# A change to a kernel

A Trainium2 kernel in raw Bass. Each change is traced through the code before it is run; then its result is given, and at the end why.

## The inputs

The reference program's inputs, by name, type and shape:

~~~text
x: float32 [6250, 256]
src: int32 [106250]
dst: int32 [106250]
L0_gnn_W1: float32 [256, 256]
L0_gnn_b1: float32 [256]
L0_gnn_W2: float32 [256, 256]
L0_gnn_b2: float32 [256]
L0_mix_Wq: float32 [256, 256]
L0_mix_Wkv: float32 [512, 256]
L0_mix_Wproj: float32 [256, 256]
L0_mix_bproj: float32 [256]
L0_ffn_router_w: float32 [32, 256]
L0_ffn_router_b: float32 [32]
L0_ffn_W1: float32 [32, 256, 64]
L0_ffn_b1: float32 [32, 64]
L0_ffn_W2: float32 [32, 64, 256]
L0_ffn_b2: float32 [32, 256]
~~~

## The kernel

This version passes the check below. Parts that the changes do not touch are left out, as marked.

~~~python
from contextlib import ExitStack
import concourse.bass as bass
from concourse import mybir
ALU = mybir.AluOpType
ACT = mybir.ActivationFunctionType
F32 = mybir.dt.float32
I32 = mybir.dt.int32
U32 = mybir.dt.uint32
N, D = 6250, 256
NB, NS = 125, 50
E = 106250
GC = 18
NG = 49
GE = 128 * GC
EC = NG * GC
FC = 16
FG = 52
FE = 128 * FC
EF = FG * FC
ROW = 10
ER = E // 128
NR = ER // ROW
NR2 = NR + 1
CUTS = (0, 4, 12, NG)
LATE = 5
AT_ONCE = 16
BY_STEP = 5
PEEL = 16
NI = NS // 2
NW = NI * GC
QP = (NG + 1) // 2
RING = 8
TAIL = QP % RING
DH = 32
NE, H = 32, 64
YW = 2 * D + 2
W1_AT = -(-NE * (D + 1) // YW)
FIRST = 14080
FREE = FIRST // YW
PG = 80
CH = PG // 2
XR = D + 4
C_MEAN, C_VAR, C_RSTD, C_ID = D, D + 1, D + 2, D + 3
C_EXP = C_VAR
NOBODY = 1 << 20
XB = 8
WL = 7
BEHIND = 4288
AHEAD = 1
EARLY = 6
G = NS // 2
PASS = 5
UN = 8
EPS = 1e-5
BF16 = mybir.dt.bfloat16
F32R = mybir.dt.float32r
def wait(eng, sem, value):
    if isinstance(value, int) and value <= 0:
        return
    eng.wait_ge(sem, value)
def run(eng, n, stages, peel=4):
    run_mixed(eng, [(lag, n, work) for lag, work in stages], peel)
def run_mixed(eng, stages, peel, once={}):
    turns = (min(lag + n for lag, n, _ in stages) - peel) // 2
    def static(step):
        for lag, n, work in stages:
            if 0 <= step - lag < n:
                work(step - lag, (step - lag) % 2)
        if step in once:
            once[step]()
    assert all(not peel <= step < peel + 2 * turns for step in once)
    assert peel >= max(lag for lag, _, _ in stages) + 2
    for step in range(peel):
        static(step)
    with eng.Fori(0, turns) as i:
        for u in range(peel, peel + 2):
            for lag, n, work in stages:
                work(i * 2 + (u - lag), (u - lag) % 2)
    for step in range(peel + 2 * turns, max(lag + n for lag, n, _ in stages)):
        static(step)
def of_pair(work):
    def both(s, par):
        if par:
            work(s)
    return both
def run8(eng, n, stages):
    lag = max(l for l, _ in stages)
    def static(step):
        for l, work in stages:
            if 0 <= step - l < n:
                work(step - l, (step - l) % XB, (step - l) // XB)
# ... lines 92 to 99 left out
def ring(q):
    return q % RING if q < QP - TAIL else RING + q - (QP - TAIL)
def place_of(q):
    return 2 if q == QP - 1 else q % 2
def of_step(q):
    return range(min(2, NG - 2 * q))
def gps_layer(nc, x, src, dst, pairs, wkv, wyz, wq, wproj, bias3, rw, rb, w1, w2, out):
    y_table = nc.dram_tensor("y_table", [N, 2 * D], F32).ap()
    tokens_in = nc.dram_tensor("tokens_in", [PG * 128, XR], F32).ap()
    with ExitStack() as ctx:
        def sb(name, shape, dt=F32):
            return ctx.enter_context(nc.sbuf_tensor(name, shape, dt))
        def sem(name):
            return ctx.enter_context(nc.semaphore(name))
        ps = ctx.enter_context(nc.psum_tensor("ps", [128, 8, 512], F32))
        x_sb = sb("x_sb", [NB, NS, XR])
        routed = sb("routed", [128, 2, NI, NG])
        ident = sb("ident", [128, 128])
# ... lines 118 to 127 left out
        def rt(name, shape, dt=F32):
            return routing.enter_context(nc.sbuf_tensor(name, shape, dt))[:]
# ... lines 130 to 142 left out
        before = rt("before", [128, 128], BF16)
# ... lines 144 to 178 left out
        def pb(name, shape, dt=F32):
            return phase.enter_context(nc.sbuf_tensor(name, shape, dt))[:]
        prep = ExitStack()
        def prep_buffer(name, dt=F32):
            return prep.enter_context(nc.sbuf_tensor(name, [128, EC], dt))
        dst_rows = prep.enter_context(nc.sbuf_tensor("dst_rows", [128, ER], I32))
        row_i = prep.enter_context(nc.sbuf_tensor("row_i", [128, NR], I32))
        below = prep.enter_context(nc.sbuf_tensor("below", [128, NG * NR2], BF16))[:].rearrange("p (w k) -> p w k", w=NG)
        prep.enter_context(nc.sbuf_tensor("first_queries", [128, 512], F32))
        ends = prep.enter_context(nc.sbuf_tensor("ends", [128, 2 * EC], I32))[:].rearrange("p (e k) -> p e k", k=2)
# ... lines 189 to 192 left out
        w_raw = prep.enter_context(nc.sbuf_tensor("w_raw", [128, 2, 2, 2 * D], F32))
        wq_raw = prep.enter_context(nc.sbuf_tensor("wq_raw", [128, 2, D], F32))
# ... lines 195 to 204 left out
        wkv_h, wkv_l, wyz_h, wyz_l = (first.enter_context(nc.sbuf_tensor(n, [128, 2, 2 * D], F32R))[:]
                                      for n in ("wkv_h", "wkv_l", "wyz_h", "wyz_l"))
        wq_h, wq_l = (first.enter_context(nc.sbuf_tensor(n, [128, 2, D], F32R))[:] for n in ("wq_h", "wq_l"))
# ... lines 208 to 268 left out
        phase.close()
        s_in, s_w, s_id, s_c = sem("s_in"), sem("s_w"), sem("s_id"), sem("s_c")
        v_bias, v_st, v_ag, v_rs, a_xn = sem("v_bias"), sem("v_st"), sem("v_ag"), sem("v_rs"), sem("a_xn")
        p_b, pe_tr, pe_kv, pe_yz = sem("p_b"), sem("pe_tr"), sem("pe_kv"), sem("pe_yz")
        a_kx, p_kf, a_v, a_y, v_base, pe_cx = (sem(n) for n in (
            "a_kx", "p_kf", "a_v", "a_y", "v_base", "pe_cx"))
        v_cx, v_bd, pe_ct, v_ct, pe_m, v_m = (sem(n) for n in (
            "v_cx", "v_bd", "pe_ct", "v_ct", "pe_m", "v_m"))
        pe_q, a_ql, a_qp, a_qx, p_qf, pe_ks, v_ks, v_pr, v_rd = (sem(n) for n in (
            "pe_q", "a_ql", "a_qp", "a_qx", "p_qf", "pe_ks", "v_ks", "v_pr", "v_rd"))
        v_mx, v_rc, v_qs, pe_qt, a_qt, pe_at, v_at, a_nm, a_less, s_in0 = (sem(n) for n in (
            "v_mx", "v_rc", "v_qs", "pe_qt", "a_qt", "pe_at", "v_at", "a_nm", "a_less", "s_in0"))
        s_e, p_ix, v_sub, v_oh, pe_e, v_agg = (sem(n) for n in (
            "s_e", "p_ix", "v_sub", "v_oh", "pe_e", "v_agg"))
        g_in = [sem(f"g_in{k}") for k in range(UN)]
        p_ve, a_kp = sem("p_ve"), sem("a_kp")
        s_rt, s_ew, f_st, f_ag, f_mean, f_rs, f_xf, f_tr, f_xt, f_lg, f_lb = (sem(n) for n in (
            "s_rt", "s_ew", "f_st", "f_ag", "f_mean", "f_rs", "f_xf", "f_tr", "f_xt", "f_lg", "f_lb"))
        z_out, f_top, f_oe, pe_rank, f_pg, f_up, f_slot, p_eid, v_tok = (sem(n) for n in (
            "z_out", "f_top", "f_oe", "pe_rank", "f_pg", "f_up", "f_slot", "p_eid", "v_tok"))
        p_k, p_w, sc_out, f_nx, pe_xs, a_xs, a_wx, pe_hid, v_hid, pe_ys, v_ys = (sem(n) for n in (
            "p_k", "p_w", "sc_out", "f_nx", "pe_xs", "a_xs", "a_wx", "pe_hid", "v_hid", "pe_ys", "v_ys"))
        xs_in = [sem(f"xs_in{k}") for k in range(XB)]
        o_out = [sem(f"o_out{k}") for k in range(XB)]
        alone_a, alone_v, alone_gp = sem("alone_a"), sem("alone_v"), sem("alone_gp")
        r_ld, r_pad, r_v, pe_rows, r_fit, pe_fit = (sem(n) for n in (
            "r_ld", "r_pad", "r_v", "pe_rows", "r_fit", "pe_fit"))
        r_rows, r_start = sem("r_rows"), sem("r_start")
        r_win = [sem(f"r_win{k}") for k in range(3)]
        r_oh, r_pre, pe_rk, r_prod, r_r, r_ohr, v_val, pe_rt, a_rv, r_ready = (sem(n) for n in (
            "r_oh", "r_pre", "pe_rk", "r_prod", "r_r", "r_ohr", "v_val", "pe_rt", "a_rv", "r_ready"))
        a_hi, v_lo, v_o, pe_a, a_cn, pe_d, v_cm, v_cr, v_ev, x1_ready = (sem(n) for n in (
            "a_hi", "v_lo", "v_o", "pe_a", "a_cn", "pe_d", "v_cm", "v_cr", "v_ev", "x1_ready"))
        v_cols = sem("v_cols")
        p_one, b_rc, b_x1, q_c = sem("p_one"), sem("b_rc"), sem("b_x1"), sem("q_c")
        s_wr, a_wh, p_wl, v_xl, a_rl, a_xh, r_prep = (sem(n) for n in (
            "s_wr", "a_wh", "p_wl", "v_xl", "a_rl", "a_xh", "r_prep"))
        y_out = [sem(f"y_out{k}") for k in range(2)]
        w_in = g_in + [sem(f"w_in{k}") for k in range(-(-NG // WL) - UN)]
        x_v = x.rearrange("(b s) d -> b s d", s=NS)
        y_v = y_table.rearrange("(b s) d -> b s d", s=NS)
        in_v = tokens_in.rearrange("(t p) d -> p t d", p=128)
        BANK = (0, 1, 7)
        HALVES = ((0, 112), (112, NB))
        block = ctx.enter_context(nc.Block())
        def load_edges(eng, t_src, t_dst, done):
            last = E - (FG - 1) * FE
            rows = last // FC
            for t, w in ((t_src, src), (t_dst, dst)):
                eng.dma_start(t[:, 0:(FG - 1) * FC].rearrange("p (g c) -> p g c", c=FC),
                              w[0:(FG - 1) * FE].rearrange("(g p c) -> p g c", p=128, c=FC)).then_inc(done, 16)
                eng.dma_start(t[0:rows, (FG - 1) * FC:EF],
                              w[(FG - 1) * FE:(FG - 1) * FE + rows * FC].rearrange("(p c) -> p c", c=FC)).then_inc(done, 16)
                eng.dma_start(t[rows:rows + 1, (FG - 1) * FC:(FG - 1) * FC + last - rows * FC],
                              w[(FG - 1) * FE + rows * FC:E].rearrange("(p c) -> p c", p=1)).then_inc(done, 16)
        @block.sync
        def _(sp):
            def load_window(w, begin):
                sp.dma_start(ends[:, w * GC:(w + 1) * GC], pairs[bass.ds(begin, GE), :].rearrange("(p c) k -> p c k", c=GC)
                             ).then_inc(r_win[sum(w >= c for c in CUTS[1:])], 16)
            sp.dma_start(dst_rows[:], dst[0:128 * ER].rearrange("(p c) -> p c", c=ER)).then_inc(r_ld, 16)
            for a, b in HALVES:
                sp.dma_start(x_sb[a:b, 0:EARLY, 0:D], x_v[a:b, 0:EARLY]).then_inc(s_in0, 16)
            load_window(0, 0)
            sp.wait_ge(r_start, 1)
            def load_windows(w0, w1):
                for w in range(w0, w1):
                    load_window(w, sp.value_load(starts[0:1, w:w + 1], min_val=0, max_val=E - GE))
            def load_rest():
                sp.dma_start(bias_sb[:], bias3.rearrange("a d -> () a d").to_broadcast([128, 3, D])).then_inc(s_w, 16)
                sp.dma_start(wp_sb[:], wproj.rearrange("(c p) o -> p c o", p=128)).then_inc(s_w, 16)
                sp.dma_start(rw_sb[:], rw.rearrange("(c p) o -> p c o", p=128)).then_inc(s_rt, 16)
                sp.dma_start(rb_sb[:], rb.rearrange("n -> () n").to_broadcast([128, NE])).then_inc(s_rt, 16)
            load_windows(1, AT_ONCE)
            def store_y(s, par):
                sp.wait_ge(a_hi, s + 1)
                sp.wait_ge(v_lo, s + 1)
                sp.dma_start(y_v[:, bass.ds(s, 1), :], yt[:, par:par + 1, :].bitcast(F32)).then_inc(y_out[par], 16)
            def more_windows(k):
                return lambda: load_windows(AT_ONCE + k * BY_STEP, min(AT_ONCE + (k + 1) * BY_STEP, NG))
            turns = -(-(NG - AT_ONCE) // BY_STEP)
            run_mixed(sp, [(0, NS, store_y)], turns + 1, {**{k: more_windows(k) for k in range(turns)}, turns: load_rest})
            for k in range(2):
                sp.wait_ge(y_out[k], 16 * NS // 2)
# ... lines 353 to 358 left out
                sp.wait_ge(pe_d, (NI - 1) * QP + (W1_AT + 1) // 2)
            with sp.If(fast == 0):
                sp.wait_ge(x1_ready, 1)
            sp.dma_start(w2_sb, w2).then_inc(s_ew, 16)
            with sp.If(fast == 1):
                sp.wait_ge(pe_d, (NI - 1) * QP + (W1_AT * YW + 2 * NE * H) // (2 * YW) + 1)
            sp.dma_start(w1_sb, w1).then_inc(s_ew, 16)
            def load(c, k, r):
                wait(sp, o_out[k], r * 32)
                sp.dma_start(xs[:, k], in_v[:, bass.ds(c * 2, 2)]).then_inc(xs_in[k], 16)
            sp.wait_ge(sc_out, 16 * NS)
            run8(sp, CH, [(0, load)])
            for k in range(XB):
                sp.wait_ge(o_out[k], 32 * (CH // XB))
        @block.gpsimd
        def _(gp):
            gp.memset(row_w[:], 1000.0).then_inc(r_pad, 1)
            gp.iota(iota_w[:], [[1, NG], [0, 2]], base=0, channel_multiplier=0, allow_small_or_imprecise_dtypes=True).then_inc(r_pad, 1)
            gp.memset(ones_f[:], 1.0).then_inc(r_pad, 1)
            gp.memset(ident[:], 0.0).then_inc(q_c, 1)
            gp.memset(ident_b[:], 0.0).then_inc(q_c, 1)
            gp.memset(before[:], 1.0).then_inc(q_c, 1)
            gp.memset(restart[:], 1.0).then_inc(q_c, 1)
            gp.memset(mhalf[:], -0.5).then_inc(q_c, 1)
            gp.memset(nobody[:], 0.0).then_inc(q_c, 1)
            for a, b in HALVES:
                gp.dma_start(x_sb[a:b, EARLY:NS, 0:D], x_v[a:b, EARLY:NS]).then_inc(s_in, 16)
            gp.wait_ge(q_c, 6)
            for m in (ident, ident_b):
                gp.affine_select(out=m[:], in_=m[:], compare_op=ALU.not_equal, fill=1.0, base=0,
                                 pattern=[[-1, 128]], channel_multiplier=1).then_inc(q_c, 1)
            gp.affine_select(out=before[:], in_=before[:], compare_op=ALU.is_gt, fill=0.0, base=0,
                             pattern=[[1, 128]], channel_multiplier=-1).then_inc(q_c, 1)
            gp.memset(restart[:].rearrange("p (i c) -> p i c", c=GC)[:, :, 0:1], 0.0).then_inc(q_c, 1)
            for t, pattern, base, mult in ((iota_b, [[1, 256]], 1, 0), (iota_r, [[1, 128], [0, 2]], 0, 0),
                                           (iota_i, [[1, NI], [0, GC]], -NI, 0), (base_f, [[128, NG]], -1, 0)):
                gp.iota(t[:], pattern, base=base, channel_multiplier=mult, allow_small_or_imprecise_dtypes=True).then_inc(q_c, 1)
            gp.memset(nobody[:, C_ID:C_ID + 1].bitcast(I32), NOBODY).then_inc(q_c, 1)
            gp.iota(x_sb[:, :, C_ID:C_ID + 1].bitcast(I32), [[1, NS], [0, 1]], base=0, channel_multiplier=NS).then_inc(q_c, 1)
            gp.memset(hm0[:], 1.0).then_inc(s_id, 1)
            gp.memset(vv[:], 1.0).then_inc(s_id, 1)
            gp.wait_ge(s_id, 2)
            gp.affine_select(out=hm0[:].rearrange("p (a b) -> p a b", b=DH), in_=hm0[:].rearrange("p (a b) -> p a b", b=DH),
                             compare_op=ALU.is_ge, fill=0.0, base=0,
                             pattern=[[-DH, 128 // DH], [0, DH]], channel_multiplier=1).then_inc(s_id, 1)
            gp.wait_ge(s_id, 3)
            gp.affine_select(out=hmask[:].rearrange("p (a b) -> p a b", b=DH), in_=hm0[:].rearrange("p (a b) -> p a b", b=DH),
                             compare_op=ALU.is_ge, fill=0.0, base=DH - 1,
                             pattern=[[DH, 128 // DH], [0, DH]], channel_multiplier=-1).then_inc(s_id, 1)
            def root1(s):
                gp.wait_ge(v_ag, s + 1)
                wait(gp, v_rs, s - 1)
                gp.sem_inc(alone_gp, 1)
                gp.tensor_scalar(ve[:], mv[:, :, 1:2].rearrange("p t a -> p (t a)"), EPS, None, ALU.add).then_inc(p_ve, 2)
                gp.wait_ge(p_ve, s + 1)
                wait(gp, a_xn, s - 1)
                gp.tensor_tensor(rs[:], ve[:], mhalf[0:NB].to_broadcast([NB, 2]), ALU.pow).then_inc(v_rs, 2)
            def add_root(s, par):
                gp.wait_ge(a_y, s + 1)
                gp.wait_ge(a_xn, s + 1)
                gp.tensor_tensor(x_sb[:, s, 0:D], x_sb[:, s, 0:D], z[:, par], ALU.add).then_inc(v_base, 1)
            def add_keys(s, par):
                gp.wait_ge(a_kp, s + 1)
                gp.wait_ge(a_kx, s + 1)
                gp.tensor_tensor(kf[:, par], kf[:, par], kx[:, par], ALU.add).then_inc(p_kf, 1)
            def add_exponents(s, par):
                gp.wait_ge(a_qx, s + 1)
                gp.wait_ge(a_qp, s + 1)
                gp.tensor_tensor(qf_all[:, s, :], qf_all[:, s, :], qx[:, par], ALU.add).then_inc(p_qf, 1)
            def low_weights():
                for k, (h, l, w) in enumerate(((wkv_h, wkv_l, w_raw[:, 0]), (wyz_h, wyz_l, w_raw[:, 1]), (wq_h, wq_l, wq_raw[:]))):
                    gp.wait_ge(a_wh, k + 1)
                    gp.tensor_tensor(l, w, h.bitcast(F32), ALU.subtract).then_inc(p_wl, 1)
            low_weights()
            run_mixed(gp, [(AHEAD, NS, of_pair(root1)), (AHEAD + 4, NS, add_keys), (AHEAD + 4, NS, add_root), (AHEAD + 4, NS, add_exponents)], PEEL)
            gp.wait_ge(s_w, 32)
            gp.tensor_tensor(biast, bias_sb[:, 0], bias_sb[:, 1], ALU.add).then_inc(v_bias, 1)
            gp.wait_ge(v_bias, 1)
            gp.tensor_tensor(bias[:], biast, bias_sb[:, 2], ALU.add).then_inc(v_bias, 1)
            gp.wait_ge(v_bias, 2)
            for k in range(2):
                gp.wait_ge(y_out[k], 16 * NS // 2)
            gp.wait_ge(r_fit, 1)
            def windows(k):
                a, b = k * WL, min(k * WL + WL, NG)
                whole = min(b, N // 128)
                gp.dma_start(yy[:, a:whole, 0:2 * D], y_table[a * 128:whole * 128].rearrange("(w p) d -> p w d", p=128)).then_inc(w_in[k], 16)
                if b > whole:
                    gp.dma_start(yy[0:N - whole * 128, whole, 0:2 * D], y_table[whole * 128:N]).then_inc(w_in[k], 16)
            gp.wait_ge(v_base, NS)
            gp.wait_ge(pe_cx, NS)
            gp.wait_ge(p_qf, NS)
            gp.wait_ge(a_rv, NG)
            fast = gp.value_load(fits[0:1, 0:1], min_val=0, max_val=1)
            with gp.If(fast == 1):
                gp.memset(yy[:, 0:FREE, 2 * D:YW].bitcast(F32), 1.0).then_inc(p_one, 1)
                for k in range(-(-NG // WL)):
                    b = min(k * WL + WL, NG)
                    wait(gp, v_qs, min(-(-(b * YW - FIRST) // (2 * D)), G))
                    if b == NG:
                        gp.memset(yy[:, NG - 1, :].bitcast(F32), 0.0).then_inc(p_one, 1)
# ... lines 460 to 462 left out
            def add_bias(g):
                pair = x_sb[:, g * 2:g * 2 + 2, 0:D]
                gp.tensor_tensor(pair, pair, bias[0:NB].rearrange("p (a d) -> p a d", a=1).to_broadcast([NB, 2, D]), ALU.add).then_inc(p_b, 1)
            gp.wait_ge(v_at, G)
# ... lines 467 to 475 left out
            with gp.If(fast == 0):
# ... lines 477 to 501 left out
                STEPS = EF // UN
# ... lines 503 to 508 left out
            def root(g):
                for t in range(2):
                    s = g * 2 + t
                    gp.wait_ge(f_mean, g + 1)
                    gp.sem_inc(alone_gp, 1)
                    gp.tensor_scalar(fve[:, t:t + 1], x_sb[:, s, C_VAR:C_VAR + 1], EPS, None, ALU.add).then_inc(p_ve, 1)
                    gp.wait_ge(p_ve, s + 1 + NS)
                    gp.tensor_tensor(x_sb[:, s, C_RSTD:C_RSTD + 1], fve[:, t:t + 1], mhalf[0:NB], ALU.pow).then_inc(f_rs, 1)
            def expert_ids(g):
                gp.wait_ge(f_top, g * 4 + 4)
                gp.tensor_scalar(x_sb[:, g * 2:g * 2 + 2, C_EXP].bitcast(I32), best, -1.0, float(NE), ALU.mult, ALU.add).then_inc(p_eid, 1)
            def send(g):
                gp.wait_ge(f_slot, g + 1)
                gp.wait_ge(p_eid, g + 1)
                gp.wait_ge(f_rs, g * 2 + 2)
                for s in range(g * 2, g * 2 + 2):
                    gp.sem_inc(alone_gp, 1)
                    gp.indirect_dma_start(tokens_in, bass.IndirectOffsetOnAxis(ap=slot_u[:, s:s + 1], axis=0), x_sb[:, s, :], None).then_inc(sc_out, 16)
            gp.wait_ge(z_out, 32)
            for g in range(G):
# ... lines 529 to 539 left out
            def put(c, k, r):
                gp.wait_ge(v_ys, c + 1)
                for t in range(2):
                    gp.sem_inc(alone_gp, 1)
                    gp.indirect_dma_start(out, bass.IndirectOffsetOnAxis(ap=xs[:, k, t, C_ID:C_ID + 1].bitcast(U32), axis=0),
                                          ys[:, k, t, :], None, bounds_check=N - 1, oob_is_err=False).then_inc(o_out[k], 16)
            run8(gp, CH, [(0, put)])
        @block.scalar
        def _(act):
            def store_slots(g, par):
                act.wait_ge(pe_rt, g + 1)
                act.copy(routed[:, :, :, bass.ds(g, 1)].rearrange("p k i a -> p k (i a)"),
                         ps[:, 7, 0:2 * NI].rearrange("p (k i) -> p k i", k=2)).then_inc(a_rv, 1)
            def less_mean(s):
                act.wait_ge(v_ag, s + 1)
                wait(act, a_nm, s - 1)
                act.activation(less[:], mv[:, :, 0:1].rearrange("p t a -> p (t a)"), ACT.Copy, scale=-1.0).then_inc(a_less, 2)
            def norm(s):
                act.wait_ge(v_rs, s + 1)
                act.wait_ge(a_less, s + 1)
                wait(act, a_xn, s - 1)
                for t in range(2):
                    act.activation(nm[:, t:t + 1], less[:, t:t + 1], ACT.Copy, scale=rs[:, t:t + 1]).then_inc(a_nm, 1)
                wait(act, pe_tr, s - 1)
                act.wait_ge(a_nm, s + 1)
                for t in range(2):
                    act.activation(xn[:, t], x_sb[:, s - 1 + t, 0:D], ACT.Identity, bias=nm[:, t:t + 1], scale=rs[:, t:t + 1]).then_inc(a_xn, 1)
            def xt_high(s, par):
                act.wait_ge(pe_tr, s + 1)
                wait(act, pe_yz, s - 1)
                act.copy(xt_h[:, par], ps[:, 0, 0:250].rearrange("p (c n) -> p c n", c=2)).then_inc(a_xh, 1)
            def kv_act(s, par):
# ... lines 572 to 580 left out
                act.activation(qx[:, par], ps[0:NB, 0, 256:512], ACT.Relu, scale=-1.0).then_inc(a_ql, 1)
                if isinstance(s, int) and s == 0:
                    act.wait_ge(r_prep, 1)
                    act.wait_ge(p_wl, 3)
                if isinstance(s, int) and s == 11:
                    act.wait_ge(r_prep, 2)
                act.activation(qf_all[:, s, :], ps[0:NB, 0, 256:512], ACT.Relu).then_inc(a_qp, 1)
# ... lines 588 to 591 left out
                act.wait_ge(pe_yz, s + 1)
                if isinstance(s, int):
                    wait(act, y_out[par], s // 2 * 16)
                else:
# ... lines 596 to 605 left out
            act.wait_ge(s_id, 4)
            run_mixed(act, [(AHEAD + 1, NS, of_pair(norm)), (LATE + 2, NG, store_slots), (AHEAD + 3, NS, kv_act), (AHEAD + 2, NS, xt_high),
                            (AHEAD, NS, of_pair(less_mean))], PEEL)
            def keep_turned(g, par):
                act.wait_ge(pe_qt, g + 1)
                wait(act, pe_at, g - 1)
                act.copy(qsT[:, par].rearrange("p c n -> p (c n)"), ps[:, 2 + par, 0:500]).then_inc(a_qt, 1)
# ... lines 613 to 615 left out
            def counts(n, par):
                act.wait_ge(pe_a, n + 1)
                wait(act, pe_d, n - 1)
                act.copy(cnt_T[par][:].rearrange("p t h n -> p (t h n)"), ps[:, BANK[par], 0:(256 if par == 2 else 512)]).then_inc(a_cn, 1)
            def tokens(g):
                act.wait_ge(f_tr, g + 1)
                wait(act, f_lg, g)
                act.copy(xfT.rearrange("p c n -> p (c n)"), ps[:, 4, 0:500]).then_inc(f_xt, 1)
# ... lines 624 to 626 left out
                def block_counts(i):
                    for q in range(QP):
                        counts(i * QP + q, place_of(q))
                        if q == 15:
                            tokens(i - 1)
# ... lines 632 to 639 left out
            def pick(c, k, r):
                act.wait_ge(xs_in[k], r * 16 + 16)
                wait(act, pe_ys, c - 3)
                act.sem_inc(alone_a, 1)
                for t in range(2):
                    e = act.value_load(xs[0:1, k, t, C_EXP:C_EXP + 1].bitcast(I32), min_val=0, max_val=NE - 1)
                    act.copy(w1_x[:, k % 4 * 2 + t], w1_sb[:, :, bass.ds(e, 1), :].rearrange("p c e h -> p c (e h)"))
                    act.copy(w2_x[:, k % 4 * 2 + t], w2_sb[:, bass.ds(e, 1), :].rearrange("p e d -> p (e d)")).then_inc(a_wx, 1)
            def turned(c, k, r):
                act.wait_ge(pe_xs, c + 1)
                wait(act, pe_hid, c - 1)
                act.copy(xsT[:, k % 2].rearrange("p t c n -> p (t c n)"), ps[:, k % 2, :]).then_inc(a_xs, 1)
# ... lines 652 to 655 left out
        def _(pe):
            def fit():
                pe.wait_ge(r_ready, 1)
                pe.matmul(ps[0:1, 5, 0:2], ones_f[:, 0:1], good[:, 0:2], start=True, stop=True).then_inc(pe_fit, 1)
# ... lines 660 to 663 left out
            def ranks(g, par):
                pe.wait_ge(r_pre, g + 1)
                wait(pe, r_prod, g)
                total = pre[par][:].rearrange("p (i c) -> p i c", c=GC)[:, :, GC - 1:GC].to_broadcast([128, NI, GC])
                pe.matmul(ps[:, 1, 0:NW], before[:], total, start=True, stop=False)
                pe.matmul(ps[:, 1, 0:NW], ident_b[:], pre[par][:], start=False, stop=True).then_inc(pe_rk, 1)
            def route(g, par):
                pe.wait_ge(r_ohr, g + 1)
                pe.wait_ge(v_val, g + 1)
                wait(pe, a_rv, g)
                for c in range(GC):
                    mm = pe.matmul(ps[:, 7, 0:2 * NI], ohr[par][:, c // 2, :, c % 2], vals[par][:, :, :, c].rearrange("p k i -> p (k i)"),
                                   start=(c == 0), stop=(c == GC - 1))
                mm.then_inc(pe_rt, 1)
            def tr(s, par):
                pe.wait_ge(a_xn, s + 1)
                wait(pe, v_xl, s)
                wait(pe, a_qp, s)
                for c in range(2):
                    mm = pe.transpose(ps[:, 0, c * NB:(c + 1) * NB], xn[:, par, c * 128:(c + 1) * 128], ident[0:NB, 0:NB])
                mm.then_inc(pe_tr, 1)
            def project(out, par, w_h, w_l):
                for n, (t, w) in enumerate(((xt_h, w_h), (xt_h, w_l), (xt_l, w_h))):
                    for c in range(2):
                        mm = pe.matmul(out, t[:, par, c, :], w[:, c, :], start=(n == 0 and c == 0), stop=(n == 2 and c == 1))
                return mm
            def kvyz(s, par):
                pe.wait_ge(a_xh, s + 1)
                pe.wait_ge(v_xl, s + 1)
                if isinstance(s, int) and s == 0:
                    pe.wait_ge(p_wl, 3)
                wait(pe, a_kp, s - 1)
# ... lines 696 to 702 left out
            def context(s, par):
                pe.wait_ge(p_kf, s + 1)
                pe.wait_ge(a_v, s + 1)
                if isinstance(s, int) and s == 0:
                    pe.wait_ge(s_id, 4)
                for c in range(2):
                    mm = pe.matmul(ps[:, 6, c * 129:(c + 1) * 129], kf[:, par, c * 128:(c + 1) * 128], vv[:, par, c * 129:(c + 1) * 129],
                                   start=(isinstance(s, int) and s == 0 and c == 0), stop=(isinstance(s, int) and s == NS - 1),
                                   skip_group_check=True)
                mm.then_inc(pe_cx, 1)
            run_mixed(pe, [(LATE + 2, NG, route), (AHEAD + 5, NS, context), (AHEAD + 3, NS, kvyz), (AHEAD + 2, NS, tr), (LATE, NG, ranks)],
                      PEEL)
            pe.wait_ge(s_w, 32)
            pe.wait_ge(v_cx, 2)
# ... lines 717 to 728 left out
            def turn_queries(g, par):
                pe.wait_ge(v_qs, g + 1)
                wait(pe, a_qt, g - 1)
                for c in range(2):
                    for t in range(2):
                        mm = pe.transpose(ps[:, 2 + par, c * 250 + t * NB:c * 250 + (t + 1) * NB], qs[:, par, t, c * 128:(c + 1) * 128],
                                          ident[0:NB, 0:NB])
                mm.then_inc(pe_qt, 1)
            def att(g, par):
                pe.wait_ge(a_qt, g + 1)
                wait(pe, v_at, g - 1)
                if isinstance(g, int) and g == 0:
                    pe.wait_ge(v_m, 1)
                for t in range(2):
                    for c in range(2):
                        mm = pe.matmul(ps[0:NB, 6 + par, t * 256:(t + 1) * 256],
                                       qsT[:, par, c, t * NB:(t + 1) * NB], msb[:, c, :],
                                       start=(c == 0), stop=(c == 1))
                mm.then_inc(pe_at, 1)
# ... lines 748 to 750 left out
            def count(n, q):
                pe.wait_ge(v_o, n + 1)
                wait(pe, a_cn, n - 1)
                buf = ring(q)
                for t in of_step(q):
                    mm = pe.matmul(ps[:, BANK[place_of(q)], t * 256:(t + 1) * 256], oht[:, buf, t, :], ohs[:, buf, t, :], start=True, stop=True)
                mm.then_inc(pe_a, 1)
            def add_up(n, q, first, last):
                pe.wait_ge(a_cn, n + 1)
                for t in of_step(q):
                    g = q * 2 + t
                    for h in range(2):
                        w = cnt_T[place_of(q)][:, t, h, 0:NB + 1]
                        pe.matmul(ps[0:NB + 1, 2 + h, 0:D + 2], w, yy[:, g, D:YW], start=(first and t == 0), stop=False)
                        mm = pe.matmul(ps[0:NB + 1, 2 + h, 0:D], w, yy[:, g, 0:D], start=False, stop=(last and g == NG - 1))
                mm.then_inc(pe_d, 1)
            def turn(g):
                pe.wait_ge(f_xf, g * 2 + 2)
                wait(pe, f_xt, g)
                for c in range(2):
                    for t in range(2):
                        mm = pe.transpose(ps[:, 4, c * 250 + t * NB:c * 250 + (t + 1) * NB], fxf[:, t, c * 128:(c + 1) * 128],
                                          ident[0:NB, 0:NB])
                mm.then_inc(f_tr, 1)
            def logits(g):
                pe.wait_ge(f_xt, g + 1)
                wait(pe, f_lb, g)
                for t in range(2):
                    for c in range(2):
                        mm = pe.matmul(ps[0:NB, 5, t * NE:(t + 1) * NE], xfT[:, c, t * NB:(t + 1) * NB], rw_sb[:, c, :],
                                       start=(c == 0), stop=(c == 1))
                mm.then_inc(f_lg, 1)
            def ranks(g):
                pe.wait_ge(f_oe, g + 1)
                wait(pe, f_pg, g * 6)
                pe.matmul(ps[0:NB, 6, 0:2 * NE], earlier[0:NB, 0:NB], oe.rearrange("p t e -> p (t e)"), start=True, stop=False)
                pe.matmul(ps[0:NB, 6, NE:2 * NE], ones_b[0:NB, 0:NB], oe[:, 0], start=False, stop=True)
                for t in range(2):
                    mm = pe.matmul(ps[0:NB, 6, 2 * NE:3 * NE], ones_b[0:NB, 0:NB], oe[:, t], start=(t == 0), stop=(t == 1))
                mm.then_inc(pe_rank, 1)
            def block_sums(i, windows, older):
                n0 = i * QP
                def ready(q):
                    if windows:
                        for k in range(2 * q // WL, min(2 * q + 1, NG - 1) // WL + 1):
                            pe.wait_ge(w_in[k], 32 if k == (NG - 1) // WL else 16)
                        if q == 0:
                            pe.wait_ge(p_one, 1)
                        if q == FREE // 2:
                            pe.wait_ge(p_one, 3)
                for q in range(QP):
                    count(n0 + q, q)
                    if q == 1 and not windows:
                        if older:
                            logits(i - 2)
# ... lines 806 to 809 left out
                    if not windows:
                        if q == 10 and older:
                            ranks(i - 2)
                        if q == 14:
# ... lines 814 to 828 left out
            def edges(it, first, last):
                for k in range(UN):
                    pe.wait_ge(g_in[k], it * 16 + 16)
                    pe.wait_ge(v_oh, it * UN + k + 1)
                    for c in range(PASS):
                        pe.matmul(ps[0:NB, c, 0:D + 1], oneh[:, k % 2, c * NB:(c + 1) * NB], grow[:, k, D:2 * D + 1],
                                  start=(first and k == 0), stop=False, skip_group_check=True)
                        mm = pe.matmul(ps[0:NB, c, 0:D], oneh[:, k % 2, c * NB:(c + 1) * NB], grow[:, k, 0:D],
                                       start=False, stop=(last and k == UN - 1), skip_group_check=True)
                    mm.then_inc(pe_e, 1)
            STEPS = EF // UN
            with pe.If(fast == 0):
                pe.wait_ge(s_c, 4)
                def one_pass(r):
                    wait(pe, v_agg, r)
                    edges(r * STEPS, True, False)
                    with pe.Fori(1, STEPS - 1) as j:
                        edges(r * STEPS + j, False, False)
                    edges(r * STEPS + (STEPS - 1), False, True)
# ... lines 848 to 859 left out
            def turn_sorted(c, k, r):
                pe.wait_ge(f_nx, c * 2 + 2)
                wait(pe, a_xs, c - 1)
                for t in range(2):
                    for h in range(2):
                        mm = pe.transpose(ps[:, k % 2, (t * 2 + h) * 128:(t * 2 + h + 1) * 128], xsn[:, k % 2, t, h * 128:(h + 1) * 128], ident[:])
                mm.then_inc(pe_xs, 1)
            def hidden(c, k, r):
                pe.wait_ge(a_xs, c + 1)
                pe.wait_ge(a_wx, c * 2 + 2)
                wait(pe, v_hid, (c - 1) * 2)
                for t in range(2):
                    for h in range(2):
                        mm = pe.matmul(ps[0:H, 2 + k % 2, t * 128:(t + 1) * 128], w1_x[:, k % 4 * 2 + t, h, :], xsT[:, k % 2, t, h, :],
                                       start=(h == 0), stop=(h == 1))
                mm.then_inc(pe_hid, 1)
            def outputs(c, k, r):
                pe.wait_ge(v_hid, c * 2 + 2)
                wait(pe, v_ys, c - 1)
                for t in range(2):
                    mm = pe.matmul(ps[:, 4 + k % 2, t * D:(t + 1) * D], hT[:, k % 2, t, :], w2_x[:, k % 4 * 2 + t, 0:D], start=True, stop=True)
                mm.then_inc(pe_ys, 1)
# ... lines 882 to 884 left out
        def _(v):
            steps = [0]
            def then(ins):
                steps[0] += 1
                ins.then_inc(r_v, 1)
                v.wait_ge(r_v, steps[0])
# ... lines 891 to 907 left out
            def prepare(part):
                w0, w1 = CUTS[part], CUTS[part + 1]
                a, b = w0 * GC, w1 * GC
                v.wait_ge(r_win[part], 16 * (w1 - w0))
                then(v.tensor_scalar(nb_i[:, a:b], src_i[:, a:b], (NS + 1) / 2, 1.0 / NS, ALU.add, ALU.mult))
                then(v.scalar_tensor_tensor(tile_f[:, a:b], nb_i[:, a:b], -float(NS), src_i[:, a:b], ALU.mult, ALU.add))
# ... lines 914 to 922 left out
            def first_part():
                v.wait_ge(q_c, 15)
                prepare(0)
            def second_part():
                prepare(1)
            def third_part():
                prepare(2)
                v.sem_inc(r_prep, 1)
            def checks():
                then(v.tensor_reduce(good[:, 1:2], valid[:], mybir.AxisListType.X, ALU.add))
                v.wait_ge(r_r, NG)
                then(v.tensor_reduce(top[:, 0:1], rank[:], mybir.AxisListType.X, ALU.max))
                v.tensor_scalar(good[:, 0:1], top[:, 0:1], 127.0, None, ALU.is_le).then_inc(r_ready, 1)
            def fit():
                v.wait_ge(pe_fit, 1)
                then(v.tensor_scalar(top[0:1, 1:2], ps[0:1, 5, 0:1], 128.0, None, ALU.is_equal))
                then(v.tensor_scalar(top[0:1, 2:3], ps[0:1, 5, 1:2], float(E), None, ALU.is_equal))
                v.tensor_tensor(fits[:], top[0:1, 1:2], top[0:1, 2:3], ALU.mult).then_inc(r_fit, 1)
            def hot_block(g, par):
                wait(v, r_prod, g - 1)
                col = blk[:, bass.ds(g * GC, GC)].rearrange("p (a c) -> p a c", a=1).to_broadcast([128, NI, GC])
                v.tensor_tensor(ohI[par].rearrange("p (i c) -> p i c", c=GC), col, iota_i.rearrange("p (i c) -> p i c", c=GC),
                                ALU.is_equal).then_inc(r_oh, 1)
            def count_own(g, par):
                v.wait_ge(r_oh, g + 1)
                wait(v, pe_rk, g - 1)
                v.sem_inc(alone_v, 1)
                v.tensor_tensor_scan(pre[par], restart, ohI[par], 0.0, ALU.mult, ALU.add).then_inc(r_pre, 1)
            def values(g, par):
                v.wait_ge(r_oh, g + 1)
                wait(v, pe_rt, g - 1)
                over_k = [128, 2, NI, GC]
                col = vds[:, :, bass.ds(g * GC, GC)].rearrange("p k (a c) -> p k a c", a=1).to_broadcast(over_k)
                own = ohI[par].rearrange("p (k i c) -> p k i c", k=1, c=GC).to_broadcast(over_k)
                v.tensor_tensor(vals[par], own, col, ALU.mult).then_inc(v_val, 1)
            def pick_rank(g, par):
                v.wait_ge(pe_rk, g + 1)
                wait(v, r_r, g - 1)
                v.scalar_tensor_tensor(prod[par], ps[:, 1, 0:NW], -1.0, ohI[par], ALU.add, ALU.mult).then_inc(r_prod, 1)
            def sum_rank(g, par):
                v.wait_ge(r_prod, g + 1)
                with nc.allow_low_precision(reason="one term is not zero, and ranks up to 256 are exact"):
                    v.tensor_reduce(rank[:, bass.ds(g * GC, GC)], prod[par].rearrange("p (i c) -> p c i", c=GC),
                                    mybir.AxisListType.X, ALU.add).then_inc(r_r, 1)
            def hot_rank(g, par):
                v.wait_ge(r_r, g + 1)
                wait(v, pe_rt, g - 1)
                over_c = [128, GC // 2, 128, 2]
                col = rank[:, bass.ds(g * GC, GC)].rearrange("p (c a b) -> p c a b", a=1, b=2).to_broadcast(over_c)
                slots = iota_r.rearrange("p (a r b) -> p a r b", a=1, b=2).to_broadcast(over_c)
                v.tensor_tensor(ohr[par], col, slots, ALU.is_equal).then_inc(r_ohr, 1)
            def stats1(s, par):
                if isinstance(s, int) and s == 0:
                    v.wait_ge(s_in0, 32)
                if isinstance(s, int) and s == EARLY:
                    v.wait_ge(s_in, 32)
                v.sem_inc(alone_v, 1)
                v.bn_stats(st[:, par], x_sb[:, s, 0:D]).then_inc(v_st, 1)
            def stats2(s, par):
                v.wait_ge(v_st, s + 1)
                wait(v, p_ve, s - 1)
                wait(v, a_less, s - 1)
                v.sem_inc(alone_v, 1)
                v.bn_aggr(mv[:, par], st[:, par]).then_inc(v_ag, 1)
            def xt_low(s, par):
                v.wait_ge(a_xh, s + 1)
                wait(v, pe_yz, s - 1)
                v.tensor_tensor(xt_l[:, par], ps[:, 0, 0:250].rearrange("p (c n) -> p c n", c=2), xt_h[:, par].bitcast(F32),
                                ALU.subtract).then_inc(v_xl, 1)
            def low(s, par):
                v.wait_ge(a_hi, s + 1)
                v.wait_ge(a_y, s + 1)
                v.tensor_tensor(yt[:, par, 0:D], ps[0:NB, 4 + par, 0:D], yt[:, par, D:2 * D].bitcast(F32), ALU.subtract).then_inc(v_lo, 1)
            run_mixed(v, [(AHEAD, NS, stats1), (LATE + 1, NG, pick_rank), (AHEAD, NS, stats2),
                          (AHEAD + 3, NS, xt_low), (LATE, NG, hot_block), (LATE + 1, NG, sum_rank), (LATE, NG, count_own), (LATE, NG, values), (LATE + 1, NG, hot_rank), (AHEAD + 4, NS, low)],
                      PEEL, {LATE - 1: first_part, LATE + 2: second_part, LATE + 9: third_part})
            v.wait_ge(pe_cx, NS)
            v.wait_ge(s_id, 4)
            for c in range(2):
                v.tensor_copy(cx[:, c], ps[:, 6, c * 129:(c + 1) * 129]).then_inc(v_cx, 1)
            v.wait_ge(v_cx, 2)
            for c in range(2):
                v.tensor_tensor(cbd[:, c], cx[:, c, 0:128], hmask[:], ALU.mult).then_inc(v_bd, 1)
# ... lines 1006 to 1016 left out
            def keep_merged():
                v.wait_ge(pe_m, 1)
                v.tensor_copy(msb[:].rearrange("p c n -> p (c n)"), ps[:, 4, :]).then_inc(v_m, 1)
            heads = [NB, 2 * D // DH, DH]
            def of_group(g):
                return qf_all[:, bass.ds(g * 2, 2), :]
            def weigh(g, par):
                v.tensor_tensor(pr[:, par], of_group(g), ks_b.rearrange("p (a d) -> p a d", a=1).to_broadcast([NB, 2, D]), ALU.mult).then_inc(v_pr, 1)
            def add_heads(g, par):
                v.wait_ge(v_pr, g + 1)
                v.tensor_reduce(den[:, par].rearrange("p t h -> p (t h)"), pr[:, par].rearrange("p t (h d) -> p (t h) d", d=DH),
                                mybir.AxisListType.X, ALU.add).then_inc(v_rd, 1)
            def bounded(g, par):
                v.wait_ge(v_rd, g + 1)
                v.tensor_scalar(den[:, par], den[:, par], 1e-6, None, ALU.max).then_inc(v_mx, 1)
            def invert(g, par):
                v.wait_ge(v_mx, g + 1)
                v.reciprocal(rden[:, par], den[:, par]).then_inc(v_rc, 1)
            def scale(g, par):
                v.wait_ge(v_rc, g + 1)
                wait(v, pe_qt, g - 1)
                v.tensor_tensor(qs[:, par].rearrange("p t (h d) -> p (t h) d", d=DH), of_group(g).rearrange("p t (h d) -> p (t h) d", d=DH),
                                rden[:, par].rearrange("p t (h a) -> p (t h) a", a=1).to_broadcast(heads), ALU.mult).then_inc(v_qs, 1)
            def add_attention(g, par):
                v.wait_ge(pe_at, g + 1)
                pair = x_sb[:, bass.ds(g * 2, 2), 0:D]
                v.tensor_tensor(pair, pair, ps[0:NB, 6 + par, :].rearrange("p (t d) -> p t d", t=2), ALU.add).then_inc(v_at, 1)
            def columns(i):
                wait(v, v_o, i * QP)
                v.tensor_copy(cols[:], routed[:, :, bass.ds(i, 1), :].rearrange("p k a g -> p k (a g)")).then_inc(v_cols, 1)
                v.wait_ge(v_cols, i + 1)
            def hot_slots(n, q, buf):
                wait(v, pe_a, n - (RING - 1))
                for t in of_step(q):
                    c = q * 2 + t
                    v.tensor_scalar(oht[:, buf, t, :], iota_b[:, 0:128], cols[:, 0, c:c + 1], None, ALU.is_equal)
                    last = v.tensor_scalar(ohs[:, buf, t, :], iota_b[:], cols[:, 1, c:c + 1], None, ALU.is_equal)
                last.then_inc(v_o, 1)
            attention = [(lag, G, work) for lag, work in ((0, weigh), (1, invert), (4, add_attention), (0, add_heads), (1, scale), (0, bounded))]
            def first_slots(k):
                def begin():
                    if k == 0:
                        columns(0)
                    for q in (2 * k, 2 * k + 1):
                        hot_slots(q, q, ring(q))
                return begin
            with v.If(fast == 1):
                run_mixed(v, attention, 8, {1: keep_merged, G: first_slots(0), G + 1: first_slots(1), G + 2: first_slots(2)})
            with v.If(fast == 0):
                run_mixed(v, attention, 8, {1: keep_merged})
            def means(i):
                v.wait_ge(pe_d, i * QP + QP)
                v.wait_ge(p_b, i + 1)
                v.tensor_scalar(cm[:], ps[0:NB, 2:4, D], 1.0, None, ALU.max).then_inc(v_cm, 1)
                v.wait_ge(v_cm, i + 1)
                v.reciprocal(cr[:], cm[:]).then_inc(v_cr, 1)
                v.wait_ge(v_cr, i + 1)
                for h in range(2):
                    last = v.scalar_tensor_tensor(x_sb[:, i * 2 + h, 0:D], ps[0:NB, 2 + h, 0:D], cr[:, h:h + 1], x_sb[:, i * 2 + h, 0:D],
                                                  ALU.mult, ALU.add)
                last.then_inc(v_ev, 1)
            def add_bias(g):
                pair = x_sb[:, bass.ds(g * 2, 2), 0:D]
                v.tensor_tensor(pair, pair, bias[0:NB].rearrange("p (a d) -> p a d", a=1).to_broadcast([NB, 2, D]), ALU.add).then_inc(p_b, 1)
            def stats(g):
                v.sem_inc(alone_v, 1)
                for t in range(2):
                    s = g * 2 + t
                    v.bn_stats(fst[:, t], x_sb[:, s, 0:D]).then_inc(f_st, 1)
                    v.wait_ge(f_st, s + 1)
                    wait(v, f_mean, g)
                    v.sem_inc(alone_v, 1)
                    v.bn_aggr(fmv[:, t], fst[:, t]).then_inc(f_ag, 1)
                v.wait_ge(f_ag, g * 2 + 2)
                v.tensor_copy(x_sb[:, bass.ds(g * 2, 2), C_MEAN:C_MEAN + 2], fmv).then_inc(f_mean, 1)
            def norm2(g):
                v.wait_ge(f_rs, g * 2 + 2)
                wait(v, f_tr, g)
                for t in range(2):
                    s = g * 2 + t
                    v.tensor_scalar(fxf[:, t], x_sb[:, s, 0:D], x_sb[:, s, C_MEAN:C_MEAN + 1], x_sb[:, s, C_RSTD:C_RSTD + 1],
                                    ALU.subtract, ALU.mult).then_inc(f_xf, 1)
            over_t = [NB, 2, NE]
            def of_experts(a):
                return a.rearrange("p (a e) -> p a e", a=1).to_broadcast(over_t)
            def of_tokens(a):
                return a.rearrange("p (t a) -> p t a", a=1).to_broadcast(over_t)
# ... lines 1104 to 1129 left out
            def slots(g):
                open_t = of_experts(open_e)
                v.wait_ge(f_pg, g * 6 + 6)
                for t in range(2):
                    last = v.scalar_tensor_tensor(over[:, t], fresh[:, t], 0.0, gap_e, ALU.is_ge, ALU.mult)
                last.then_inc(v_tok, 1)
                v.tensor_tensor(slot_e, fresh, open_t, ALU.add).then_inc(v_tok, 1)
                v.wait_ge(v_tok, g * 4 + 2)
                v.tensor_tensor(over, over, slot_e, ALU.add).then_inc(v_tok, 1)
                v.wait_ge(v_tok, g * 4 + 3)
                v.tensor_tensor(slot_e, over, oe, ALU.mult).then_inc(v_tok, 1)
            def place(g):
                slots(g)
                v.wait_ge(v_tok, g * 4 + 4)
                with nc.allow_low_precision(reason="slots are whole numbers below 2**14"):
                    v.tensor_reduce(slot_u[:, bass.ds(g * 2, 2)], slot_e, mybir.AxisListType.X, ALU.add).then_inc(f_slot, 1)
                v.scalar_tensor_tensor(last_e, new_e, 0.0, end_e, ALU.is_gt, ALU.mult).then_inc(f_up, 1)
                v.scalar_tensor_tensor(free_e, new_e, -128.0, want_e, ALU.mult, ALU.add).then_inc(f_up, 1)
                v.tensor_copy(used, end_e[:, NE - 1:NE]).then_inc(f_up, 1)
                v.wait_ge(f_up, g * 4 + 3)
                v.scalar_tensor_tensor(open_e, last_e, 128.0, open_e, ALU.mult, ALU.max).then_inc(f_up, 1)
                v.wait_ge(f_up, g * 4 + 4)
            with v.If(fast == 1):
# ... lines 1153 to 1160 left out
                def block_step(i, older):
                    columns(i)
                    for q in range(QP):
                        hot_slots(i * QP + q, q, ring(q))
                        if q == 3:
                            means(i - 1)
                            v.wait_ge(v_ev, i)
                            stats(i - 1)
                        if q == 6 and older:
                            choose(i - 2)
                        if q == 11:
                            norm2(i - 1)
                        if q == 15 and older:
                            pages(i - 2)
                        if q == 19 and older:
                            place(i - 2)
                        if q == 22:
# ... lines 1178 to 1192 left out
            with v.If(fast == 0):
# ... lines 1194 to 1196 left out
                STEPS = EF // UN
                def hot(it, j):
                    for k in range(UN):
                        v.wait_ge(pe_e, it * UN + k - 1)
                        v.tensor_scalar(oneh[:, k % 2], nodes[:].rearrange("p a b -> p (a b)"),
                                        srcf[:, bass.ds(j * UN + k, 1)], None, ALU.is_equal).then_inc(v_oh, 1)
                def one_pass(r):
                    v.wait_ge(v_sub, r + 1)
                    for k in range(UN):
                        wait(v, pe_e, r * STEPS * UN + (k - 1 if k >= 2 else 0))
                        v.tensor_scalar(oneh[:, k % 2], nodes[:].rearrange("p a b -> p (a b)"), srcf[:, k:k + 1], None, ALU.is_equal).then_inc(v_oh, 1)
                    with v.Fori(1, STEPS) as j:
                        hot(r * STEPS + j, j)
                    v.wait_ge(pe_e, r * STEPS * UN + STEPS * UN)
                    v.tensor_copy(agg2[:, bass.ds(r * PASS, PASS), :], ps[0:NB, 0:PASS, 0:D + 1]).then_inc(v_agg, 1)
                    v.wait_ge(v_oh, r * STEPS * UN + STEPS * UN)
                    v.tensor_scalar(srcf[:], srcf[:], -float(PASS), None, ALU.add).then_inc(v_sub, 1)
# ... lines 1214 to 1224 left out
                with v.Fori(0, NS) as t:
                    v.scalar_tensor_tensor(x_sb[:, t, 0:D], agg2[:, t, 0:D], rc[:, bass.ds(t, 1)], x_sb[:, t, 0:D], ALU.mult, ALU.add).then_inc(b_x1, 1)
                v.wait_ge(b_x1, NS)
                v.sem_inc(x1_ready, 1)
                def router(g, older):
                    stats(g)
                    if older:
                        place(g - 1)
                    norm2(g)
                    choose(g)
                    pages(g)
# ... lines 1236 to 1239 left out
            def norm_sorted(c, k, r):
                v.wait_ge(xs_in[k], r * 16 + 16)
                wait(v, pe_xs, c - 1)
                for t in range(2):
                    v.tensor_scalar(xsn[:, k % 2, t], xs[:, k, t, 0:D], xs[:, k, t, C_MEAN:C_MEAN + 1], xs[:, k, t, C_RSTD:C_RSTD + 1],
                                    ALU.subtract, ALU.mult).then_inc(f_nx, 1)
            def hidden_out(c, k, r):
                v.wait_ge(pe_hid, c + 1)
                wait(v, pe_ys, c - 1)
                for t in range(2):
                    v.tensor_scalar(hT[0:H, k % 2, t, :], ps[0:H, 2 + k % 2, t * 128:(t + 1) * 128], w2_x[0:H, k % 4 * 2 + t, D:D + 1], 0.0,
                                    ALU.add, ALU.max).then_inc(v_hid, 1)
            def experts_out(c, k, r):
                v.wait_ge(pe_ys, c + 1)
                wait(v, o_out[k], r * 32)
                v.scalar_tensor_tensor(ys[:, k], ps[:, 4 + k % 2, :].rearrange("p (t d) -> p t d", d=D), 0.0, xs[:, k, :, 0:D],
                                       ALU.max, ALU.add).then_inc(v_ys, 1)
            v.wait_ge(p_w, 1)
            run8(v, CH, [(4, experts_out), (0, norm_sorted), (2, hidden_out)])
_OUT = ((N, D), "float32")
def kernel(**inputs):
# ... lines 1261 to 1276 left out
    for name, v in lay.items():
        v = np.ascontiguousarray(v)
        arrays[f"in_{name}"] = v
        args.append(nc.dram_tensor(f"in_{name}", v.shape, mybir.dt.from_np(v.dtype), kind="ExternalInput").ap())
    args.append(nc.dram_tensor("out_0", _OUT[0], F32, kind="ExternalOutput").ap())
# ... lines 1282 to 1285 left out
~~~

## The check

Each version is built for the chip and then run in the instruction-level simulator with its race detector on. The run must end, and the outputs must be finite and agree with the reference within bounds. A version can fail by a data race, a semaphore race, a deadlock, NaN or inf, wrong values, a read of memory that it has not written, or a refusal by the build. The simulator fills memory that was never written with NaN and refuses most reads of bytes that still belong to an earlier tile.

## Change 1, to the kernel above

~~~diff
--- before.py
+++ after.py
@@ -48,6 +48,7 @@
 BEHIND = 4288
 AHEAD = 1
 EARLY = 6
+SOON = 16
 G = NS // 2
 PASS = 5
 UN = 8
@@ -382,7 +383,7 @@
             gp.memset(mhalf[:], -0.5).then_inc(q_c, 1)
             gp.memset(nobody[:], 0.0).then_inc(q_c, 1)
             for a, b in HALVES:
-                gp.dma_start(x_sb[a:b, EARLY:NS, 0:D], x_v[a:b, EARLY:NS]).then_inc(s_in, 16)
+                gp.dma_start(x_sb[a:b, EARLY:SOON, 0:D], x_v[a:b, EARLY:SOON]).then_inc(s_in, 16)
             gp.wait_ge(q_c, 6)
             for m in (ident, ident_b):
                 gp.affine_select(out=m[:], in_=m[:], compare_op=ALU.not_equal, fill=1.0, base=0,
@@ -429,8 +430,12 @@
                 for k, (h, l, w) in enumerate(((wkv_h, wkv_l, w_raw[:, 0]), (wyz_h, wyz_l, w_raw[:, 1]), (wq_h, wq_l, wq_raw[:]))):
                     gp.wait_ge(a_wh, k + 1)
                     gp.tensor_tensor(l, w, h.bitcast(F32), ALU.subtract).then_inc(p_wl, 1)
+            def load_late_x():
+                gp.wait_ge(r_win[0], 16 * CUTS[1])
+                for a, b in HALVES:
+                    gp.dma_start(x_sb[a:b, SOON:NS, 0:D], x_v[a:b, SOON:NS]).then_inc(s_in, 16)
             low_weights()
-            run_mixed(gp, [(AHEAD, NS, of_pair(root1)), (AHEAD + 4, NS, add_keys), (AHEAD + 4, NS, add_root), (AHEAD + 4, NS, add_exponents)], PEEL)
+            run_mixed(gp, [(AHEAD, NS, of_pair(root1)), (AHEAD + 4, NS, add_keys), (AHEAD + 4, NS, add_root), (AHEAD + 4, NS, add_exponents)], PEEL, {AHEAD + 2: load_late_x})
             gp.wait_ge(s_w, 32)
             gp.tensor_tensor(biast, bias_sb[:, 0], bias_sb[:, 1], ALU.add).then_inc(v_bias, 1)
             gp.wait_ge(v_bias, 1)
@@ -976,6 +981,8 @@
                     v.wait_ge(s_in0, 32)
                 if isinstance(s, int) and s == EARLY:
                     v.wait_ge(s_in, 32)
+                if isinstance(s, int) and s == SOON - 2:
+                    v.wait_ge(s_in, 64)
                 v.sem_inc(alone_v, 1)
                 v.bn_stats(st[:, par], x_sb[:, s, 0:D]).then_inc(v_st, 1)
             def stats2(s, par):
~~~

### Trace

1. Hunks in order.
- `SOON = 16` is a new constant.
- The two Pool-queue loads of `x_sb[a:b, EARLY:NS, 0:D]` shrink to steps 6..15, still +16 each on `s_in`.
- New `load_late_x` waits on `r_win[0]`, then issues two DMAs of steps 16..49, also +16 each on `s_in`.
- gpsimd's `run_mixed` gains `once={3: load_late_x}`.
- `stats1` gains a wait `s_in >= 64` at s = 14.

2. Coverage and shapes. Sync loads 0:6 under `s_in0`, the first Pool pair loads 6:16, and the late pair loads 16:50. HALVES gives rows 0..111 and 112..124, so all 125 rows and 50 steps are written once. Source and destination slices match, and these are plain fp32 HBM to SBUF copies, legal from gpsimd. No allocation changes.

3. Is the static hook legal? `once` is asserted to avoid `peel <= step < peel + 2*turns`. With peel = 16, key 3 is below 16. The hook runs after gpsimd step 3's stages, where only `root1`'s odd/even wrapper is active: step 2 runs `root1(1)`, and step 3 has s = 2 and does nothing. The adds begin at step 5.

4. Can `gp.wait_ge(r_win[0], 64)` deadlock? CUTS[1] = 4, so windows 0..3 give 4*16 = 64. Sync issues window 0 first, then windows 1..15 after `r_start`, before any `store_y`. Vector itself needs these four at step 4, in `first_part`. Its `stats2` for s = 3 in that step needs `p_ve >= 2`, which `root1(1)` at gpsimd step 2 supplies ahead of the new wait. The producer of `r_start` is in left-out lines; no printed line makes it need gpsimd beyond step 3. No cycle shows.

5. Does the new Vector wait sit before the first late read? `stats1` has lag 1, so static steps 0..15 carry s = 0..14 and the loop begins with s = 15. At s = 14 the argument is an int and `s_in >= 64` executes. Four DMAs give exactly 64. Loop trips s = 15, 16, ... and the tail up to 49 follow on Vector. Full coverage of all four loads is guaranteed there.

6. Are the later users of steps 16..49 covered? ScalarE's `norm(17)` reads steps 16 and 17 after `v_rs >= 18`; `root1(17)` waits `v_ag >= 18`, which comes from Vector statistics after the wait at 64. `add_root` waits `a_xn`. These accesses are ordered through that chain.

7. Do the late DMAs overlap gpsimd's own writes? The iota into `x_sb` touches column `C_ID` = 259, while DMAs write columns 0:256. Disjoint.

8. Does the old wait at 32 still mean what it meant? At Vector step 7, s = 6 runs `v.wait_ge(s_in, 32)` and then `bn_stats` of step 6. Formerly 32 was the total of `s_in`, so only the first pair could reach it. Now four increments of 16 exist. What keeps the late two after this wait, or after the first pair completes? The issuing path is `q_c`, `s_id`, `a_wh`, then `root1(1)` with `v_ag >= 2`, then `r_win[0] >= 64`. Statistics for s = 0 and 1 depend on `s_in0`, and `r_win[0]` counts sync's window loads. None waits on `s_in`, nor on Vector s = 6 at step 7. The printed lines therefore allow the late pair in flight while the first pair is unfinished.

9. Could the common Pool queue supply the order? The Trainium skill's page "DMA: Bandwidth & Descriptors" says two DMAs on the same engine or queue are not ordered by it, and warns that with two in-flight DMAs on one semaphore, a later one's early per-engine increments can fill an earlier count. Example: first pair contributes 16 + 10, late pair 6, and the sum is 32 with some partitions of steps 6..15 still unwritten. So the wait at 32 can be met by different increments.

10. Consequence. `bn_stats` of step 6 may then read before its DMA lands, a data race that follows from the ambiguous wait. Neighbouring waits keep this separation: `s_in0` apart from `s_in`, and three `r_win` semaphores per window group.

11. Forecast. Deadlock, coverage and hook placement close. The remaining fault is the shared `s_in`: 32 is an intermediate value with four unordered DMAs behind it. The ambiguous wait precedes the data access it should protect, so a semaphore race is expected first. What remains uncertain is whether the detector credits same-queue order.

Verdict before the run: it fails with a semaphore race (chance of passing: 14 in 100).

### Result

The version failed with a semaphore race.

~~~text
SemaphoreRace: DVE (I-7573) waits for semaphore $100 s_in >= 32, which can be met by Pool (I-938) (incremented it to 16), Pool (I-939) (incremented it to 32) and also by Pool (I-973) (incremented it to 48), Pool (I-974) (incremented it to 64): on hardware the wait may pass after either.
~~~

## Trying a fix

Steps 8 and 9 found it: Pool I-938 and I-939 are the early pair (to 16 and 32), I-973 and I-974 the late pair (to 48 and 64), and DVE I-7573 is the `s_in >= 32` wait. The late pair needs its own count.

~~~diff
--- before.py
+++ after.py
@@ -302,4 +302,5 @@
             "a_hi", "v_lo", "v_o", "pe_a", "a_cn", "pe_d", "v_cm", "v_cr", "v_ev", "x1_ready"))
         v_cols = sem("v_cols")
+        s_late = sem("s_late")
         p_one, b_rc, b_x1, q_c = sem("p_one"), sem("b_rc"), sem("b_x1"), sem("q_c")
         s_wr, a_wh, p_wl, v_xl, a_rl, a_xh, r_prep = (sem(n) for n in (
@@ -434,5 +435,5 @@
                 gp.wait_ge(r_win[0], 16 * CUTS[1])
                 for a, b in HALVES:
-                    gp.dma_start(x_sb[a:b, SOON:NS, 0:D], x_v[a:b, SOON:NS]).then_inc(s_in, 16)
+                    gp.dma_start(x_sb[a:b, SOON:NS, 0:D], x_v[a:b, SOON:NS]).then_inc(s_late, 16)
             low_weights()
             run_mixed(gp, [(AHEAD, NS, of_pair(root1)), (AHEAD + 4, NS, add_keys), (AHEAD + 4, NS, add_root), (AHEAD + 4, NS, add_exponents)], PEEL, {AHEAD + 2: load_late_x})
@@ -983,5 +984,5 @@
                     v.wait_ge(s_in, 32)
                 if isinstance(s, int) and s == SOON - 2:
-                    v.wait_ge(s_in, 64)
+                    v.wait_ge(s_late, 32)
                 v.sem_inc(alone_v, 1)
                 v.bn_stats(st[:, par], x_sb[:, s, 0:D]).then_inc(v_st, 1)
~~~

Each wait now names the whole total of its semaphore: 32 on `s_in` for steps 6 to 15, 32 on `s_late` for steps 16 to 49. One semaphore is added to roughly 155 printed ones. The late wait stays at s = 14, ahead of every late read. What remains is a left-out wait on `s_in` or a left-out dependency that makes the `r_win[0]` wait block Pool; both look unlikely. Chance of passing: 90 in 100.

The patched version passed the check.

The pass confirms the forecast: `s_late` removes the ambiguity, the added semaphore builds, and the risks it named in left-out lines did not show; the patched version was not run on a chip. The patch cures the fault. It keeps the split load, the hook and its `r_win[0]` wait, and adds no wait, only moves one to another semaphore. No other printed wait on `s_in` needs mending.

## Why change 1 failed

The rule is one semaphore per in-flight slot where a wait names less than the total of the DMAs in flight, from the Trainium skill's page "DMA: Bandwidth & Descriptors". Before the change, 32 was the whole total of `s_in`, so the wait at s = 6 could pass only after both loads.

A chip could be harmed: `bn_stats` of step 6 could read bytes not yet landed. That needs the first pair still in flight when the late pair starts completing; not run.

The trace in hindsight. The trace's verdict was right. Step 8 decided it, and step 9 gave the arithmetic: 16 + 10 + 6 = 32. Step 10 misstates a neighbour: `r_win` holds three semaphores in all, one per window group, not three per group. Coverage recounts as 6 + 10 + 34 = 50 steps, `r_win[0]` as 4 × 16 = 64, and the static steps 0..15 do carry s = 0..14. Step 4 left the producer of `r_start` open because its lines are left out, and step 8's path passes through `a_wh`, whose increments are also not printed. The result settles the doubt of step 11: the checker does not credit same-queue order between these DMAs. The patched version shows that the hook's place and its `r_win[0]` wait do not deadlock in the simulator.

To carry over. When a bulk load is split and the new part increments the old semaphore, recheck every existing wait on it: a value that was the full total becomes intermediate. Unless the later DMAs are issued only after the earlier ones are known complete, or after the wait that counts them has passed, the later part needs its own semaphore, or the old wait must be raised to the new total.
